# Vector-engine reordering in attention, and moved waits and row-index copy in the expert block pipeline

A Trainium2 kernel in raw Bass, reviewed for correctness before it was run.

## The reference

~~~python
import numpy as np
import jax
import jax.numpy as jnp
def _softmax(x, axis=-1):
    return jax.nn.softmax(x, axis=axis)
def _gelu(x):
    return jax.nn.gelu(x, approximate=True)
def _silu(x):
    return jax.nn.silu(x)
def _sigmoid(x):
    return jax.nn.sigmoid(x)
def _layernorm(x, axis=-1, eps=1e-05):
    m = jnp.mean(x, axis=axis, keepdims=True)
    v = jnp.var(x, axis=axis, keepdims=True)
    return (x - m) / jnp.sqrt(v + eps)
def _scatter_add(tgt, idx, src, axis=0):
    return tgt.at[idx].add(src)
def _segment_sum(src, seg, n):
    return jax.ops.segment_sum(src, seg, n)
kernel_name = 'mk_xattn_seq_d1_seqx_r8_bf12a1'
def setup_inputs(seed: int=0):
    np.random.seed(seed)
    _w = jnp.asarray
    def _rec_inputs():
        import jax
        import jax.numpy as jnp
        _rk = jax.random.key(seed)
        x = -0.0002928 + 1 * jax.random.normal(jax.random.fold_in(_rk, 1), (32, 128, 128), jnp.float32)
        _lenS = 128 - jax.random.randint(jax.random.fold_in(_rk, 7), (32,), 0, max(1, 128 // 4) + 1, jnp.int32)
        _lenS2 = 120 - jax.random.randint(jax.random.fold_in(_rk, 8), (32,), 0, max(1, 120 // 4) + 1, jnp.int32)
        _ctx_1024P = jax.random.normal(jax.random.fold_in(_rk, 11), (32, 16, 128), jnp.float32)
        _ctx_1024c = jax.random.dirichlet(jax.random.fold_in(_rk, 511), 0.3 * jnp.ones((16,), jnp.float32), (32, 120))
        _ctx_1024t = jnp.einsum('bsk,bkd->bsd', _ctx_1024c, _ctx_1024P)
        _ctx_1024t = _ctx_1024t * jax.lax.rsqrt(jnp.mean(jnp.square(_ctx_1024t)) + 1e-12) * 0.953939
        ctx_1024 = -1.39393e-06 + 0.999914 * (_ctx_1024t + 0.3 * jax.random.normal(jax.random.fold_in(_rk, 611), (32, 120, 128), jnp.float32))
        return (x, ctx_1024)
    x, ctx_1024 = _rec_inputs()
    def _L0_xattn_setup():
        import jax, jax.numpy as jnp
        import numpy as np
        B, S, SE, D, H, FF, E, K = (2, 256, 256, 128, 16, 512, 8, 2)
        HD = D // H
        def _layernorm(x, g, b):
            m = x.mean(-1, keepdims=True)
            v = ((x - m) ** 2).mean(-1, keepdims=True)
            return (x - m) / jnp.sqrt(v + 1e-05) * g + b
        def _attn(q_in, k_in, v_in, wq, bq, wk, bk, wv, bv, wo, bo, causal):
            Bq, Sq, Dm = q_in.shape
            Sk = k_in.shape[1]
            Q = (q_in @ wq + bq).reshape(Bq, Sq, H, HD)
            Kp = (k_in @ wk + bk).reshape(Bq, Sk, H, HD)
            V = (v_in @ wv + bv).reshape(Bq, Sk, H, HD)
            scores = jnp.einsum('bqhd,bkhd->bhqk', Q, Kp) / jnp.sqrt(jnp.float32(HD))
            if causal:
                mask = jnp.tril(jnp.ones((Sq, Sk), bool))
                scores = jnp.where(mask, scores, -jnp.inf)
            a = jax.nn.softmax(scores, axis=-1)
            o = jnp.einsum('bhqk,bkhd->bqhd', a, V).reshape(Bq, Sq, Dm)
            return o @ wo + bo
        def _moe(x, rw, rb, w1, b1, w2, b2):
            T = x.shape[0] * x.shape[1]
            xf = x.reshape(T, D)
            router_weights = jax.nn.softmax(xf @ rw + rb, axis=-1)
            topw, topi = jax.lax.top_k(router_weights, K)
            topw = jax.nn.softmax(topw, axis=-1)
            combine = jnp.zeros((T, E), xf.dtype).at[jnp.arange(T)[:, None], topi].add(topw)
            h = jax.nn.gelu(jnp.einsum('td,edf->etf', xf, w1) + b1[:, None, :], approximate=False)
            eo = jnp.einsum('etf,efd->etd', h, w2) + b2[:, None, :]
            out = jnp.einsum('etd,te->td', eo, combine)
            return out.reshape(x.shape)
        key = jax.random.key(seed)
        ks = jax.random.split(key, 32)
        w = lambda k, shape: jax.random.normal(k, shape, jnp.float32) * 0.02
        inp = {'x': jax.random.normal(ks[0], (B, S, D), jnp.float32), 'encoder_output': jax.random.normal(ks[1], (B, SE, D), jnp.float32), 'sa_wq': w(ks[2], (D, D)), 'sa_bq': jnp.zeros((D,), jnp.float32), 'sa_wk': w(ks[3], (D, D)), 'sa_bk': jnp.zeros((D,), jnp.float32), 'sa_wv': w(ks[4], (D, D)), 'sa_bv': jnp.zeros((D,), jnp.float32), 'sa_wo': w(ks[5], (D, D)), 'sa_bo': jnp.zeros((D,), jnp.float32), 'ca_wq': w(ks[6], (D, D)), 'ca_bq': jnp.zeros((D,), jnp.float32), 'ca_wk': w(ks[7], (D, D)), 'ca_bk': jnp.zeros((D,), jnp.float32), 'ca_wv': w(ks[8], (D, D)), 'ca_bv': jnp.zeros((D,), jnp.float32), 'ca_wo': w(ks[9], (D, D)), 'ca_bo': jnp.zeros((D,), jnp.float32), 'ln1_g': jnp.ones((D,), jnp.float32), 'ln1_b': jnp.zeros((D,), jnp.float32), 'ln2_g': jnp.ones((D,), jnp.float32), 'ln2_b': jnp.zeros((D,), jnp.float32), 'ln3_g': jnp.ones((D,), jnp.float32), 'ln3_b': jnp.zeros((D,), jnp.float32), 'router_w': w(ks[10], (D, E)), 'router_b': jnp.zeros((E,), jnp.float32), 'e_w1': w(ks[11], (E, D, FF)), 'e_b1': jnp.zeros((E, FF), jnp.float32), 'e_w2': w(ks[12], (E, FF, D)), 'e_b2': jnp.zeros((E, D), jnp.float32)}
        return inp
    _L0_xattn_all = _L0_xattn_setup()
    _L0_xattn_in = {k: v for k, v in _L0_xattn_all.items() if k in ('sa_wq', 'sa_bq', 'sa_wk', 'sa_bk', 'sa_wv', 'sa_bv', 'sa_wo', 'sa_bo', 'ca_wq', 'ca_bq', 'ca_wk', 'ca_bk', 'ca_wv', 'ca_bv', 'ca_wo', 'ca_bo', 'ln1_g', 'ln1_b', 'ln2_g', 'ln2_b', 'ln3_g', 'ln3_b', 'router_w', 'router_b', 'e_w1', 'e_b1', 'e_w2', 'e_b2')}
    del _L0_xattn_all
    return {'x': x, 'ctx_1024': ctx_1024, 'L0_xattn_sa_wq': _L0_xattn_in['sa_wq'], 'L0_xattn_sa_bq': _L0_xattn_in['sa_bq'], 'L0_xattn_sa_wk': _L0_xattn_in['sa_wk'], 'L0_xattn_sa_bk': _L0_xattn_in['sa_bk'], 'L0_xattn_sa_wv': _L0_xattn_in['sa_wv'], 'L0_xattn_sa_bv': _L0_xattn_in['sa_bv'], 'L0_xattn_sa_wo': _L0_xattn_in['sa_wo'], 'L0_xattn_sa_bo': _L0_xattn_in['sa_bo'], 'L0_xattn_ca_wq': _L0_xattn_in['ca_wq'], 'L0_xattn_ca_bq': _L0_xattn_in['ca_bq'], 'L0_xattn_ca_wk': _L0_xattn_in['ca_wk'], 'L0_xattn_ca_bk': _L0_xattn_in['ca_bk'], 'L0_xattn_ca_wv': _L0_xattn_in['ca_wv'], 'L0_xattn_ca_bv': _L0_xattn_in['ca_bv'], 'L0_xattn_ca_wo': _L0_xattn_in['ca_wo'], 'L0_xattn_ca_bo': _L0_xattn_in['ca_bo'], 'L0_xattn_ln1_g': _L0_xattn_in['ln1_g'], 'L0_xattn_ln1_b': _L0_xattn_in['ln1_b'], 'L0_xattn_ln2_g': _L0_xattn_in['ln2_g'], 'L0_xattn_ln2_b': _L0_xattn_in['ln2_b'], 'L0_xattn_ln3_g': _L0_xattn_in['ln3_g'], 'L0_xattn_ln3_b': _L0_xattn_in['ln3_b'], 'L0_xattn_router_w': _L0_xattn_in['router_w'], 'L0_xattn_router_b': _L0_xattn_in['router_b'], 'L0_xattn_e_w1': _L0_xattn_in['e_w1'], 'L0_xattn_e_b1': _L0_xattn_in['e_b1'], 'L0_xattn_e_w2': _L0_xattn_in['e_w2'], 'L0_xattn_e_b2': _L0_xattn_in['e_b2']}
def reference(x, ctx_1024, L0_xattn_sa_wq, L0_xattn_sa_bq, L0_xattn_sa_wk, L0_xattn_sa_bk, L0_xattn_sa_wv, L0_xattn_sa_bv, L0_xattn_sa_wo, L0_xattn_sa_bo, L0_xattn_ca_wq, L0_xattn_ca_bq, L0_xattn_ca_wk, L0_xattn_ca_bk, L0_xattn_ca_wv, L0_xattn_ca_bv, L0_xattn_ca_wo, L0_xattn_ca_bo, L0_xattn_ln1_g, L0_xattn_ln1_b, L0_xattn_ln2_g, L0_xattn_ln2_b, L0_xattn_ln3_g, L0_xattn_ln3_b, L0_xattn_router_w, L0_xattn_router_b, L0_xattn_e_w1, L0_xattn_e_b1, L0_xattn_e_w2, L0_xattn_e_b2):
    import jax
    import jax.numpy as jnp
    def _L0_xattn_ref(x, encoder_output, sa_wq, sa_bq, sa_wk, sa_bk, sa_wv, sa_bv, sa_wo, sa_bo, ca_wq, ca_bq, ca_wk, ca_bk, ca_wv, ca_bv, ca_wo, ca_bo, ln1_g, ln1_b, ln2_g, ln2_b, ln3_g, ln3_b, router_w, router_b, e_w1, e_b1, e_w2, e_b2):
        import jax, jax.numpy as jnp
        import numpy as np
        B, S, SE, D, H, FF, E, K = (2, 256, 256, 128, 16, 512, 8, 2)
        HD = D // H
        def _layernorm(x, g, b):
            m = x.mean(-1, keepdims=True)
            v = ((x - m) ** 2).mean(-1, keepdims=True)
            return (x - m) / jnp.sqrt(v + 1e-05) * g + b
        def _attn(q_in, k_in, v_in, wq, bq, wk, bk, wv, bv, wo, bo, causal):
            Bq, Sq, Dm = q_in.shape
            Sk = k_in.shape[1]
            Q = (q_in @ wq + bq).reshape(Bq, Sq, H, HD)
            Kp = (k_in @ wk + bk).reshape(Bq, Sk, H, HD)
            V = (v_in @ wv + bv).reshape(Bq, Sk, H, HD)
            scores = jnp.einsum('bqhd,bkhd->bhqk', Q, Kp) / jnp.sqrt(jnp.float32(HD))
            if causal:
                mask = jnp.tril(jnp.ones((Sq, Sk), bool))
                scores = jnp.where(mask, scores, -jnp.inf)
            a = jax.nn.softmax(scores, axis=-1)
            o = jnp.einsum('bhqk,bkhd->bqhd', a, V).reshape(Bq, Sq, Dm)
            return o @ wo + bo
        def _moe(x, rw, rb, w1, b1, w2, b2):
            T = x.shape[0] * x.shape[1]
            xf = x.reshape(T, D)
            router_weights = jax.nn.softmax(xf @ rw + rb, axis=-1)
            topw, topi = jax.lax.top_k(router_weights, K)
            topw = jax.nn.softmax(topw, axis=-1)
            combine = jnp.zeros((T, E), xf.dtype).at[jnp.arange(T)[:, None], topi].add(topw)
            h = jax.nn.gelu(jnp.einsum('td,edf->etf', xf, w1) + b1[:, None, :], approximate=False)
            eo = jnp.einsum('etf,efd->etd', h, w2) + b2[:, None, :]
            out = jnp.einsum('etd,te->td', eo, combine)
            return out.reshape(x.shape)
        x = _layernorm(x + _attn(x, x, x, sa_wq, sa_bq, sa_wk, sa_bk, sa_wv, sa_bv, sa_wo, sa_bo, True), ln1_g, ln1_b)
        x = _layernorm(x + _attn(x, encoder_output, encoder_output, ca_wq, ca_bq, ca_wk, ca_bk, ca_wv, ca_bv, ca_wo, ca_bo, False), ln2_g, ln2_b)
        x = _layernorm(x + _moe(x, router_w, router_b, e_w1, e_b1, e_w2, e_b2), ln3_g, ln3_b)
        return x
    x = _L0_xattn_ref(x, ctx_1024, L0_xattn_sa_wq, L0_xattn_sa_bq, L0_xattn_sa_wk, L0_xattn_sa_bk, L0_xattn_sa_wv, L0_xattn_sa_bv, L0_xattn_sa_wo, L0_xattn_sa_bo, L0_xattn_ca_wq, L0_xattn_ca_bq, L0_xattn_ca_wk, L0_xattn_ca_bk, L0_xattn_ca_wv, L0_xattn_ca_bv, L0_xattn_ca_wo, L0_xattn_ca_bo, L0_xattn_ln1_g, L0_xattn_ln1_b, L0_xattn_ln2_g, L0_xattn_ln2_b, L0_xattn_ln3_g, L0_xattn_ln3_b, L0_xattn_router_w, L0_xattn_router_b, L0_xattn_e_w1, L0_xattn_e_b1, L0_xattn_e_w2, L0_xattn_e_b2)
    return x
_drawn_inputs = setup_inputs
def setup_inputs(seed=0):
    import zlib
    import numpy as np
    out = dict(_drawn_inputs(seed))
    spreads = {'L0_xattn_sa_bq': (0.0, 0.8),
     'L0_xattn_sa_bk': (0.0, 2.0),
     'L0_xattn_sa_bv': (0.0, 0.273),
     'L0_xattn_sa_bo': (0.0, 0.1),
     'L0_xattn_ca_bq': (0.0, 2.0),
     'L0_xattn_ca_bk': (0.0, 2.0),
     'L0_xattn_ca_bv': (0.0, 0.313),
     'L0_xattn_ca_bo': (0.0, 0.1),
     'L0_xattn_ln1_g': (1.0, 0.2),
     'L0_xattn_ln1_b': (0.0, 0.1),
     'L0_xattn_ln2_g': (1.0, 0.2),
     'L0_xattn_ln2_b': (0.0, 0.1),
     'L0_xattn_ln3_g': (1.0, 0.2),
     'L0_xattn_ln3_b': (0.0, 0.1),
     'L0_xattn_router_b': (0.0, 0.1),
     'L0_xattn_e_b1': (0.0, 0.516),
     'L0_xattn_e_b2': (0.0, 0.1)}
    factors = {'L0_xattn_sa_wq': 8.0,
     'L0_xattn_sa_wk': 8.0,
     'L0_xattn_sa_wv': 4.606,
     'L0_xattn_ca_wq': 8.0,
     'L0_xattn_ca_wk': 8.0}
    for name, (base, spread) in spreads.items():
        noise = np.random.default_rng([zlib.crc32(name.encode()), seed]).standard_normal(out[name].shape)
        drawn = base * np.exp(spread * noise) if base else spread * noise
        out[name] = jnp.asarray(drawn.astype(out[name].dtype))
    for name, factor in factors.items():
        out[name] = (out[name] * factor).astype(out[name].dtype)
    return out
~~~

## The kernel before

This version passed the check below.

Parts that the change does not touch are left out, as marked.

~~~python
import concourse.bass as bass
from concourse import mybir
from contextlib import ExitStack
fp32 = mybir.dt.float32
bf16 = mybir.dt.bfloat16
ALU = mybir.AluOpType
ACT = mybir.ActivationFunctionType
AX = mybir.AxisListType
B, SQ, SK, D, H = 32, 128, 120, 128, 16
HD = D // H
GB = 4
G = B // GB
HB = GB // 2
NT = GB * SQ
NU = H // 4
NP = H // 2
SLOTS = 6
ROWS = 2 * SLOTS * HD
SHIFT = 3
EPS = 1e-5
SCORE_SCALE = 1.0 / float(HD) ** 0.5
MASKED = -1e30
SELF, CROSS = 0, 1
KEYS = (SQ, SK)
# ... lines 25 to 49 left out
def attention(nc, ctx, t, x2_all, banks):
    sb = lambda n, s, d=fp32: ctx.enter_context(nc.sbuf_tensor(n, s, d))
    both = lambda n, s, d=fp32: [sb(f"{n}_self", s, d), sb(f"{n}_cross", s, d)]
    sem = lambda n: ctx.enter_context(nc.semaphore(n))
# ... lines 54 to 90 left out
    VALUES, SUMS, ROWS_OUT = slice(0, 128), slice(128, 256), slice(256, 384)
    q_dram = [nc.dram_tensor(f"q_dram{k}", (H, 3 * HD, NT), bf16, kind="Internal").ap() for k in (SELF, CROSS)]
    k_dram = [nc.dram_tensor(f"k_dram{k}", (H, 3 * HD, GB * KEYS[k]), bf16, kind="Internal").ap() for k in (SELF, CROSS)]
    m_dram = [nc.dram_tensor(f"m_dram{k}", (SHIFT * H, NT), bf16, kind="Internal").ap() for k in (SELF, CROSS)]
# ... lines 95 to 116 left out
    pvs_done = sems("pvs_done")
    recip_done, heads_done = sems("recip_done"), sems("heads_done")
    y_done = sems("y_done")
    sum_done, stats_done, aggr_done = sems("sum_done"), sems("stats_done"), sems("aggr_done")
# ... lines 121 to 148 left out
    ALL_LOADS = 16 * len(loads)
    CONSTS = 9
    @block.sync
    def _(sp):
# ... lines 153 to 163 left out
        def stage(kind, g):
# ... lines 165 to 177 left out
            if exists(g + 1):
                n = g + 1
                KT = GB * KEYS[kind]
# ... lines 181 to 211 left out
    def _(pe):
        pe.wait_ge(const_in, ALL_LOADS)
        pe.wait_ge(consts, CONSTS)
        def turn_shift(kind, g, half, clear):
            clear()
            wait_apart(pe, m_split[kind], 2 * g + half + 1, passed)
            for b in range(half * HB, (half + 1) * HB):
                out = m1[0:SHIFT * H, :].bitcast(bf16)[:, b * SQ:(b + 1) * SQ]
                last = nc.tensor.transpose(out, max_parts[kind][:, b].rearrange("p r h -> p (r h)"), ident_b[:])
            last.then_inc(m_turned[kind], 1)
        def stage(kind, g):
            nk, ng = behind(kind, g)
# ... lines 224 to 242 left out
            for b in range(GB):
                nat = (kind, g, GB - 1) if b == 0 else (nk, ng, b - 1)
                nat_before = (kind, g, GB - 2) if b == 0 else (kind, g, GB - 1) if b == 1 else (nk, ng, b - 2)
                last = (kind, g, b - 1) if b >= 1 else (pk, pg, GB - 1)
                for u in range(NU):
                    if main:
# ... lines 249 to 285 left out
                    if u == 0 and exists(ago[1]):
                        k_, g_, b_ = ago
                        wait(pe, heads_done[k_], 4 * g_ + b_ + 1)
                        nc.tensor.matmul(o_bank[b_ % 2][:, ROWS_OUT], heads_t[:, b_ % 2],
                                         wo[k_][:], start=True, stop=True).then_inc(y_done[k_], 1)
                    if u in (1, 2) and exists(last[1]):
                        k_, g_, b_ = last
                        keys = KEYS[k_]
                        if u == 1:
# ... lines 295 to 298 left out
                            if b_ == 0:
                                wait(pe, v_copied[k_], g_ + 1)
                            if (w := two_batches_ago(*last)) is not None:
                                wait(pe, sum_done[w[0]], 4 * w[1] + w[2] + 1)
                        for c in range(4):
                            for j in range(4):
                                lhs = (v_wide[k_][0:keys, b_, j, 32 * c:32 * c + 32] if u == 1
                                       else head_ones[0:keys, 32 * c:32 * c + 32])
                                mm = nc.tensor.matmul(o_bank[b_ % 2][32 * j:32 * j + 32, VALUES if u == 1 else SUMS], lhs,
                                                      probs[0:keys, b_ % 2, 4 * j + c], start=c == 0, stop=c == 3)
                        if u == 2:
                            mm.then_inc(pvs_done[k_], 1)
                    if (b, u) == (1, 0) and main:
                        turn_shift(kind, g, 1, lambda: m1_clear(0))
# ... lines 313 to 334 left out
                    if (b, u) == (2, 1) and exists(g + 1):
                        KT = GB * KEYS[kind]
# ... lines 337 to 348 left out
    def _(act):
# ... lines 350 to 362 left out
        def stage(kind, g):
# ... lines 364 to 366 left out
            for b in range(GB):
                for u in range(NU):
                    if exists(g):
                        if u == 0 and (w := two_batches_ago(kind, g, b)) is not None:
                            wait(act, pvs_done[w[0]], 4 * w[1] + w[2] + 1)
                        wait(act, t_done[kind], 16 * g + 4 * b + u + 1)
                        nc.scalar.activation(probs[0:keys, b % 2, 4 * u:4 * u + 4].rearrange("p h q -> p (h q)"),
# ... lines 374 to 380 left out
                        wait(act, z_turned, pg + 1)
                        nc.scalar.activation(x1_t[:], m1[:], ACT.Identity, bias=ln_b_col[:], scale=ln_g_col[:]).then_inc(x1_copied, 1)
                    if (b, u) == (2, 1) and exists(g + 1):
                        wait(act, k_done[kind], g + 2)
                        wait(act, qk_stored[kind], 16 * 6 * (g + 1))
                        nc.scalar.activation(k_parts[kind][:, 0, 0:GB * keys], m1[:, 0:GB * keys], ACT.Identity,
                                             bias=bk[kind][:]).then_inc(k_first[kind], 1)
                    if (b, u) == (2, 3) and exists(g + 1):
                        wait(act, q_done[kind], g + 2)
                        nc.scalar.activation(q_parts[kind][:, 0, :], m0[:], ACT.Identity, bias=bq[kind][:]).then_inc(q_first[kind], 1)
                    if (b, u) == (3, 0) and exists(ng):
                        copy_shift(nk, ng, 0)
        stages(act, stage)
    @block.vector
    def _(dve):
        nc.vector.memset(q_diag[SELF][:].rearrange("p a c t -> p (a c t)").bitcast(fp32), 0.0).then_inc(consts, 1)
        for kind in (SELF, CROSS):
            nc.vector.memset(k_pack[kind][96:128].rearrange("p a t -> p (a t)"), 1.0).then_inc(consts, 1)
        dve.wait_ge(const_in, ALL_LOADS)
        def stage(kind, g):
            nk, ng = behind(kind, g)
            pk, pg = before(kind, g)
            for b in range(GB):
                nat = (kind, g, GB - 1) if b == 0 else (nk, ng, b - 1)
                last = (kind, g, b - 1) if b >= 1 else (pk, pg, GB - 1)
                ago = (kind, g, b - 2) if b >= 2 else (pk, pg, b + 2)
                for u in range(NU):
                    if exists(nat[1]):
                        k_, g_, b_ = nat
                        keys = KEYS[k_]
                        wait(dve, nat_done[k_], 16 * g_ + 4 * b_ + u + 1)
                        nc.vector.tensor_reduce(row_max[k_][:, b_, 4 * u:4 * u + 4],
                                                n_bank[u % 2][:, 0:4 * keys].rearrange("p (h k) -> p h k", h=4),
                                                AX.X, ALU.max, negate=True).then_inc(max_done[k_], 1)
                    if u == 0 and exists(ago[1]):
                        k_, g_, b_ = ago
                        wait(dve, y_done[k_], 4 * g_ + b_ + 1)
                        if b_ == 0:
                            wait(dve, resid_done[k_], g_ + 1)
                        nc.vector.tensor_tensor(summed[k_][:, b_], o_bank[b_ % 2][:, ROWS_OUT],
                                                resid[k_][:, b_], ALU.add).then_inc(sum_done[k_], 1)
                    if u == 1 and exists(ago[1]):
                        k_, g_, b_ = ago
                        wait(dve, sum_done[k_], 4 * g_ + b_ + 1)
                        nc.vector.bn_stats(stats[k_][:, b_], summed[k_][:, b_]).then_inc(stats_done[k_], 1)
                        wait_apart(dve, stats_done[k_], 4 * g_ + b_ + 1, passed)
                        nc.vector.bn_aggr(mean_var[k_][:, b_], stats[k_][:, b_]).then_inc(aggr_done[k_], 1)
                    if (b, u) == (1, 1) and exists(ng):
                        keys = KEYS[nk]
                        wait(dve, v_done[nk], ng + 1)
                        for j in range(GB):
                            out = v_wide[nk][0:keys, j].rearrange("p j (c r) -> p j c r", r=40)[:, :, :, 0:HD]
                            op = nc.vector.tensor_tensor(out, m0[0:keys, j * D:(j + 1) * D].rearrange("p (j c i) -> p j c i", j=4, i=HD),
                                                         bv_rows[nk][0:keys].rearrange("p (j c i) -> p j c i", j=4, i=HD), ALU.add)
                        op.then_inc(v_copied[nk], 1)
                    if (b, u) == (1, 3) and exists(pg):
                        wait(dve, rstd_done[pk], pg + 1)
                        for j in range(GB):
                            op = nc.vector.tensor_scalar(z[pk][:, j], summed[pk][:, j], mean_var[pk][:, j, 0:1], rstd[pk][:, j:j + 1],
                                                         ALU.subtract, ALU.mult)
                        op.then_inc(z_done[pk], 1)
                    if (b, u) == (2, 2) and exists(g + 1):
                        KT = GB * KEYS[kind]
                        wait(dve, k_first[kind], g + 2)
                        nc.vector.scalar_tensor_tensor(k_res[:, 0:KT], m1[:, 0:KT], bk[kind][:], k_parts[kind][:, 0, 0:KT], ALU.add,
                                                       ALU.subtract).then_inc(k_rest[kind], 1)
                    if (b, u) == (3, 0) and exists(g + 1):
                        wait(dve, q_first[kind], g + 2)
                        nc.vector.scalar_tensor_tensor(q_res[:], m0[:], bq[kind][:], q_parts[kind][:, 0, :], ALU.add,
                                                       ALU.subtract).then_inc(q_rest[kind], 1)
                    if u == 3 and exists(last[1]):
                        k_, g_, b_ = last
                        wait(dve, pvs_done[k_], 4 * g_ + b_ + 1)
                        nc.vector.reciprocal(recip[:, b_ % 2], o_bank[b_ % 2][:, SUMS]).then_inc(recip_done[k_], 1)
                        wait(dve, recip_done[k_], 4 * g_ + b_ + 1)
                        nc.vector.tensor_tensor(heads_t[:, b_ % 2], o_bank[b_ % 2][:, VALUES], recip[:, b_ % 2],
                                                ALU.mult).then_inc(heads_done[k_], 1)
        stages(dve, stage)
    @block.gpsimd
    def _(pool):
        nc.gpsimd.memset(ident[:], 0.0).then_inc(const_step, 1)
        nc.gpsimd.memset(mask[:].rearrange("p h k -> p (h k)"), 0.0).then_inc(const_step, 1)
        nc.gpsimd.memset(head_ones[:], 0.0).then_inc(const_step, 1)
        nc.gpsimd.memset(minus_half[:], -0.5)
        for kind in (SELF, CROSS):
            nc.gpsimd.memset(v_wide[kind][:].rearrange("p b j c -> p (b j c)"), 0.0).then_inc(consts, 1)
        pool.wait_ge(const_step, 3)
        nc.gpsimd.affine_select(out=ident[:], in_=ident[:], compare_op=ALU.not_equal, fill=1.0, base=0,
                                pattern=[[-1, 128]], channel_multiplier=1).then_inc(const_step, 1)
        nc.gpsimd.affine_select(out=mask[:], in_=mask[:], compare_op=ALU.is_ge, fill=MASKED, base=0,
                                pattern=[[0, 4], [-1, SQ]], channel_multiplier=1).then_inc(consts, 1)
        nc.gpsimd.memset(head_ones[:].rearrange("p (c r) -> p c r", r=40)[:, :, 0:HD], 1.0).then_inc(consts, 1)
        pool.wait_ge(const_step, 4)
        nc.gpsimd.tensor_copy(ident_b[:], ident[:]).then_inc(consts, 1)
        nc.gpsimd.memset(q_diag[CROSS][:].rearrange("p a c t -> p (a c t)").bitcast(fp32), 0.0).then_inc(consts, 1)
        pool.wait_ge(const_in, ALL_LOADS)
        nc.gpsimd.tensor_tensor(res_rows[:], ln_b_rows[SELF][:], bo_rows[CROSS][:], ALU.add).then_inc(const_step, 1)
        pool.wait_ge(const_step, 5)
        def split_shift(kind, g, half):
            hb = slice(half * HB, (half + 1) * HB)
            parts, rest = max_parts[kind][:, hb], max_rest
            wait_apart(pool, max_done[kind], 16 * g + 8 * (half + 1), passed)
            nc.gpsimd.tensor_copy(parts[:, :, 0], row_max[kind][:, hb]).then_inc(m_part[kind], 1)
            wait_apart(pool, m_part[kind], 3 * (2 * g + half) + 1, passed)
# ... lines 485 to 496 left out
        def stage(kind, g):
            nk, ng = behind(kind, g)
            pk, pg = before(kind, g)
            for b in range(GB):
                for u in range(NU):
# ... lines 502 to 517 left out
                    if (b, u) == (2, 0) and pk == CROSS and exists(pg):
                        wait_apart(pool, z_done[CROSS], pg + 1, passed)
                        wait_apart(pool, x2_done, pg, passed)
                        nc.gpsimd.tensor_tensor(zg[CROSS][:], z[CROSS][:], rows(ln_g_rows[CROSS]), ALU.mult).then_inc(zg_done[CROSS], 1)
                        wait_apart(pool, zg_done[CROSS], pg + 1, passed)
                        nc.gpsimd.tensor_tensor(x2_all[:, bass.ds(pg * GB, GB), :], zg[CROSS][:], rows(ln_b_rows[CROSS]), ALU.add).then_inc(x2_done, 1)
                    if (b, u) == (2, 2) and kind == SELF and exists(ng):
                        wait_apart(pool, z_done[SELF], ng + 1, passed)
                        wait_apart(pool, sum_done[CROSS], 4 * ng, passed)
                        wait_apart(pool, resid_done[CROSS], ng, passed)
                        nc.gpsimd.tensor_tensor(zg[SELF][:], z[SELF][:], rows(ln_g_rows[SELF]), ALU.mult).then_inc(zg_done[SELF], 1)
                        wait_apart(pool, zg_done[SELF], ng + 1, passed)
                        nc.gpsimd.tensor_tensor(resid[CROSS][:], zg[SELF][:], rows(res_rows), ALU.add).then_inc(resid_done[CROSS], 1)
# ... lines 531 to 538 left out
E_, FF, TOPK = 8, 512, 2
FC = FF // 128
TOK = B * SQ
NTILE = TOK // 128
BLK = 256
RS = TOK + BLK
NULL_ROW = E_ * RS
ROW = D + 1
BLOCKS = TOPK * TOK // BLK + E_ - 1
SPARE = BLOCKS - TOPK * TOK // BLK
TRASH = TOPK * TOK
PADS = E_ + SPARE
def routing(nc, ctx, t, x2_all, weights, counts_tab, rows_dram, banks):
    sb = lambda n, s, d=fp32: ctx.enter_context(nc.sbuf_tensor(n, s, d))
    sem = lambda n: ctx.enter_context(nc.semaphore(n))
    i32 = mybir.dt.int32
    block_expert, block_row = counts_tab
    rw, rb_rows = sb("rw", [D, E_]), sb("rb_rows", [128, E_])
# ... lines 557 to 567 left out
    w1 = {n: sb(f"r_{n}", [128, GB]) for n in ("top", "total", "inv", "best", "first", "best_b", "first_b", "gap", "egap", "den", "inv2", "slot_a", "slot_b")}
    id_base = sb("r_id_base", [128, TOPK, GB], i32)
    chosen = sb("r_chosen", [128, GB, E_], bf16)
    run = sb("r_run", [128, GB + 1, E_])
    slot = sb("r_slot", [128, TOPK, GB], i32)
    m0, m1, m2 = banks
    step, const_in, consts = sem("r_step"), sem("r_const_in"), sem("r_consts")
# ... lines 575 to 581 left out
    CONSTS = 7
# ... lines 583 to 588 left out
    bexp2 = sb("r_bexp2", [1, BLOCKS]); brow3 = sb("r_brow3", [1, BLOCKS])
    pad_at = sb("r_pad_at", [1, E_]); pad_row = sb("r_pad_row", [1, E_], i32)
    def rep(ap, n=E_):
        return ap.unsqueeze(2).to_broadcast([128, GB, n])
    def rows(ap):
        return ap.unsqueeze(1).to_broadcast([128, GB, E_])
    with nc.Block() as block:
# ... lines 596 to 609 left out
        def _(pool):
# ... lines 611 to 622 left out
            nc.gpsimd.iota(row_id[:], [[TOK, TOPK], [128, GB]], base=0, channel_multiplier=1, allow_small_or_imprecise_dtypes=True).then_inc(consts, 1)
            nc.gpsimd.iota(pad[:, :, :, D:ROW].bitcast(i32), [[BLK, PADS], [128, BLK // 128], [0, 1]], base=TRASH, channel_multiplier=1)
            nc.gpsimd.iota(jt[:], [[BLK, 16]], base=0, channel_multiplier=0, allow_small_or_imprecise_dtypes=True)
            nc.gpsimd.affine_select(out=tri[:], in_=tri[:], compare_op=ALU.is_ge, fill=0.0, base=0,
# ... lines 627 to 629 left out
            with pool.Fori(0, G) as g:
                wait_apart(pool, staged, g + 1, passed)
                for k in range(TOPK):
                    op = nc.gpsimd.iota(stage[:, k, :, D:ROW].bitcast(i32), [[128, GB], [0, 1]], base=k * TOK, channel_multiplier=1)
                op.then_inc(ids_done, 1)
                wait_apart(pool, ids_done, 2 * g + 1, passed)
                wait_apart(pool, base_done, g + 1, passed)
                nc.gpsimd.tensor_tensor(stage[:, :, :, D].bitcast(i32), stage[:, :, :, D].bitcast(i32), id_base[:], ALU.add).then_inc(ids_done, 1)
                wait_apart(pool, ids_done, 2 * g + 2, passed)
                nc.gpsimd.tensor_scalar(id_base[:], id_base[:], NT, None, ALU.add).then_inc(base_done, 1)
# ... lines 640 to 661 left out
        def _(act):
            with act.Fori(0, G) as g:
# ... lines 664 to 673 left out
                nc.scalar.activation(w1["egap"][:], w1["gap"][:], ACT.Exp).then_inc(gap_exped, 1)
        @block.vector
        def _(dve):
            v = nc.vector
            v.memset(run[:, GB], 0.0)
            v.memset(id_base[:], 0).then_inc(base_done, 1)
            dve.wait_ge(const_in, 32)
            dve.wait_ge(consts, CONSTS)
            STEPS = 27
            with dve.Fori(0, G) as g:
# ... lines 684 to 693 left out
                link(v.tensor_reduce(w1["total"][:], w8["expo"][:], AX.X, ALU.add))
                link(v.reciprocal(w1["inv"][:], w1["total"][:]))
                link(v.tensor_tensor(w8["prob"][:], w8["expo"][:], rep(w1["inv"][:]), ALU.mult))
                link(v.tensor_reduce(w1["best"][:], w8["prob"][:], AX.X, ALU.max))
                link(v.tensor_tensor(w8["equal"][:], w8["prob"][:], rep(w1["best"][:]), ALU.is_equal))
                link(v.tensor_tensor(w8["sel"][:], w8["equal"][:], rows(first_weight[:]), ALU.mult))
                link(v.tensor_reduce(w1["first"][:], w8["sel"][:], AX.X, ALU.max))
                link(v.tensor_tensor(w8["one_a"][:], w8["sel"][:], rep(w1["first"][:]), ALU.is_equal))
                link(v.scalar_tensor_tensor(w8["prob_b"][:], w8["one_a"][:], -2.0, w8["prob"][:], ALU.mult, ALU.add))
                link(v.tensor_reduce(w1["best_b"][:], w8["prob_b"][:], AX.X, ALU.max))
                v.tensor_tensor(w1["gap"][:], w1["best_b"][:], w1["best"][:], ALU.subtract).then_inc(gap_done, 1)
                link(v.tensor_tensor(w8["equal_b"][:], w8["prob_b"][:], rep(w1["best_b"][:]), ALU.is_equal))
                link(v.tensor_tensor(w8["sel_b"][:], w8["equal_b"][:], rows(first_weight[:]), ALU.mult))
                link(v.tensor_reduce(w1["first_b"][:], w8["sel_b"][:], AX.X, ALU.max))
                link(v.tensor_tensor(w8["one_b"][:], w8["sel_b"][:], rep(w1["first_b"][:]), ALU.is_equal))
                v.tensor_tensor(chosen[:], w8["one_a"][:], w8["one_b"][:], ALU.add).then_inc(chosen_done, 1)
                dve.wait_ge(gap_exped, g + 1)
                link(v.tensor_scalar(w1["den"][:], w1["egap"][:], 1.0, None, ALU.add))
                link(v.reciprocal(w1["inv2"][:], w1["den"][:]))
                v.tensor_copy(weights[:, 0, bass.ds(g * GB, GB)], w1["inv2"][:])
                v.tensor_tensor(weights[:, 1, bass.ds(g * GB, GB)], w1["egap"][:], w1["inv2"][:], ALU.mult)
                dve.wait_ge(counted, g + 1)
                link(v.tensor_copy(run[:, 0], run[:, GB]))
# ... lines 717 to 719 left out
                link(v.tensor_tensor(w8["pos"][:], w8["pos"][:], rows(region[:]), ALU.add))
                v.tensor_tensor(w8["pick_a"][:], w8["pos"][:], w8["one_a"][:], ALU.mult)
                link(v.tensor_tensor(w8["pick_b"][:], w8["pos"][:], w8["one_b"][:], ALU.mult))
                v.tensor_reduce(w1["slot_a"][:], w8["pick_a"][:], AX.X, ALU.add)
                link(v.tensor_reduce(w1["slot_b"][:], w8["pick_b"][:], AX.X, ALU.add))
# ... lines 725 to 737 left out
            then(v.tensor_reduce(nb[:], nb3[:], AX.X, ALU.add))
            then(v.tensor_tensor(end3[:], tri[:], nb[:].unsqueeze(1).to_broadcast([1, E_, E_]), ALU.mult))
            then(v.tensor_reduce(end[:], end3[:], AX.X, ALU.add))
            then(v.tensor_tensor(start[:], end[:], nb[:], ALU.subtract))
# ... lines 742 to 744 left out
            then(v.tensor_tensor(inside[:], reached[:], past[:], ALU.subtract))
            then(v.scalar_tensor_tensor(base8[:], start[:], -float(BLK), region[0:1], ALU.mult, ALU.add))
            then(v.scalar_tensor_tensor(at8[:], jb[:], float(BLK), many(base8[:]), ALU.mult, ALU.add))
            then(v.tensor_tensor(at8b[:], at8[:], inside[:], ALU.mult))
            v.tensor_reduce(brow[:], at8b[:], AX.X, ALU.add)
            v.tensor_reduce(used[:], inside[:], AX.X, ALU.add)
            then(v.tensor_reduce(bexp[:], past[:], AX.X, ALU.add))
            then(v.tensor_scalar(used0[:], used[:], -1.0, 1.0, ALU.mult, ALU.add))
            then(v.scalar_tensor_tensor(spare[:], jb[:, :, 0], end[:, E_ - 1:E_], used0[:], ALU.subtract, ALU.mult))
            then(v.tensor_scalar(spare2[:], spare[:], float(BLK), None, ALU.mult))
            then(v.scalar_tensor_tensor(brow2[:], used0[:], float(NULL_ROW), spare2[:], ALU.mult, ALU.add))
            then(v.tensor_tensor(brow3[:], brow2[:], brow[:], ALU.add))
            then(v.tensor_scalar(bexp2[:], bexp[:], float(E_ - 1), None, ALU.min))
            v.tensor_copy(block_row[:], brow3[:])
            then(v.tensor_copy(block_expert[:], bexp2[:]))
def experts(nc, ctx, t, x2_all, weights, counts_tab, rows_dram, out, banks):
    sb = lambda n, s, d=fp32: ctx.enter_context(nc.sbuf_tensor(n, s, d))
    sem = lambda n: ctx.enter_context(nc.semaphore(n))
    i32 = mybir.dt.int32
    block_expert, block_row = counts_tab
    two = lambda n, s, d=fp32: [sb(f"{n}{i}", s, d) for i in range(2)]
    w1 = two("w1_", [D, FF])
    w2 = sb("w2_all", [128, E_, FC, D])
    b1 = sb("b1_all", [128, E_, FC])
    b2 = sb("b2_all", [128, E_, D])
    ident = sb("ident_e", [128, 128])
    xr = two("x_rows", [128, BLK // 128, ROW])
    xt = two("x_t", [D, BLK])
    hid = two("hidden", [128, FC, BLK])
    res = two("result", [128, BLK // 128, D])
    where = two("where", [128, BLK // 128], i32)
    const_in, consts = sem("e_const_in"), sem("e_consts")
    passed = sem("e_passed")
    ident_zero = sem("e_ident_zero")
    w1_in = [sem(f"w1_in{i}") for i in range(2)]
    x_in = [sem(f"rows_in{i}") for i in range(2)]
    x_turned, x_copied, up_done, gelu_done, down_done, res_done, where_done, placed = (sem(f"e_{n}") for n in (
        "x_turned", "x_copied", "up_done", "gelu_done", "down_done", "res_done", "where_done", "placed"))
    xb, hb, yb = banks
    result_dram = nc.dram_tensor("result_dram", (TRASH + PADS * BLK, D), fp32, kind="Internal").ap()
    def blocks(engine, body):
        with engine.Fori(0, BLOCKS - 1, 2) as j:
            body(j, 0)
            body(j + 1, 1)
        body(BLOCKS - 1, (BLOCKS - 1) % 2)
    assert BLOCKS % 2 == 1
    NT2 = BLK // 128
    with nc.Block() as block:
        @block.sync
        def _(sp):
            sp.dma_start(w2[:], t["L0_xattn_e_w2"].rearrange("e (c p) d -> p e c d", p=128)).then_inc(const_in, 16)
            sp.dma_start(b1[:], t["L0_xattn_e_b1"].rearrange("e (c p) -> p e c", p=128),
                         allow_slow_non_contiguous=True).then_inc(const_in, 16)
            sp.dma_start(b2[:], t["L0_xattn_e_b2"].partition_broadcast(128)).then_inc(const_in, 16)
            def body(j, i):
                wait(sp, up_done, FC * (j - 1))
                wait(sp, where_done, j - 1)
                e = sp.value_load(block_expert[0:1, bass.ds(j, 1)], min_val=0, max_val=E_ - 1)
                at = sp.value_load(block_row[0:1, bass.ds(j, 1)], min_val=0, max_val=NULL_ROW + (SPARE - 1) * BLK)
                sp.dma_start(w1[i][:], t["L0_xattn_e_w1"][bass.ds(e, 1)].rearrange("a d f -> d (a f)")).then_inc(w1_in[i], 16)
                sp.dma_start(xr[i][:], rows_dram[bass.ds(at, BLK)].rearrange("(a p) r -> p a r", p=128)).then_inc(x_in[i], 16)
            body(0, 0)
            body(1, 1)
            with sp.Fori(2, BLOCKS - 1, 2) as j:
                body(j, 0)
                body(j + 1, 1)
            body(BLOCKS - 1, 0)
        @block.tensor
        def _(pe):
            pe.wait_ge(const_in, 48)
            pe.wait_ge(consts, 1)
            def turn(j, n, i):
                pe.wait_ge(x_in[i], 16 * (n + 1))
                wait(pe, x_copied, j - 1)
                for a in range(NT2):
                    mm = nc.tensor.transpose(xb[i][:, a * 128:(a + 1) * 128], xr[i][:, a, 0:D], ident[:])
                mm.then_inc(x_turned, 1)
            def up(j, n, i):
                pe.wait_ge(w1_in[i], 16 * (n + 1))
                pe.wait_ge(x_copied, j + 1)
                for c in range(FC):
                    if c % 2 == 0:
                        wait(pe, gelu_done, FC * (j - 2) + c + 2)
                    nc.tensor.matmul(hb[2 * i + c // 2][:, c % 2 * BLK:(c % 2 + 1) * BLK], w1[i][:, c * 128:(c + 1) * 128], xt[i][:],
                                     start=True, stop=True).then_inc(up_done, 1)
            def down(j, i):
                e = pe.value_load(block_expert[0:1, bass.ds(j, 1)], min_val=0, max_val=E_ - 1)
                pe.wait_ge(gelu_done, FC * (j + 1))
                wait(pe, res_done, j - 1)
                for a in range(NT2):
                    for c in range(FC):
                        mm = nc.tensor.matmul(yb[i][:, a * D:(a + 1) * D], hid[i][:, c, a * 128:(a + 1) * 128],
                                              w2[:, bass.ds(e, 1), c, :].rearrange("p a d -> p (a d)"), start=c == 0, stop=c == FC - 1)
                mm.then_inc(down_done, 1)
            turn(0, 0, 0)
# ... lines 840 to 851 left out
                up(2 * n + 2, n + 1, 0)
                down(2 * n + 1, 1)
            down(BLOCKS - 1, 0)
        @block.scalar
        def _(act):
            act.wait_ge(const_in, 48)
            def body(j, i):
                e = act.value_load(block_expert[0:1, bass.ds(j, 1)], min_val=0, max_val=E_ - 1)
                for c in range(FC):
                    act.wait_ge(up_done, FC * j + c + 1 if c % 2 else FC * j + c + 2)
                    if c == 0:
                        wait(act, down_done, j - 1)
                    nc.scalar.activation(hid[i][:, c, :], hb[2 * i + c // 2][:, c % 2 * BLK:(c % 2 + 1) * BLK], ACT.Gelu,
                                         bias=b1[:, bass.ds(e, 1), c]).then_inc(gelu_done, 1)
            body(0, 0)
            body(1, 1)
            with act.Fori(2, BLOCKS - 1, 2) as j:
                body(j, 0)
                body(j + 1, 1)
            body(BLOCKS - 1, 0)
        @block.vector
        def _(dve):
            dve.wait_ge(const_in, 48)
            def copy_x(j, i):
                dve.wait_ge(x_turned, j + 1)
                wait(dve, up_done, FC * (j - 1))
                nc.vector.tensor_copy(xt[i][:], xb[i][:, 0:BLK]).then_inc(x_copied, 1)
                wait(dve, placed, 16 * NT2 * (j - 1))
                nc.vector.tensor_copy(where[i][:], xr[i][:, :, D].bitcast(i32)).then_inc(where_done, 1)
            def finish(j, i):
                e = dve.value_load(block_expert[0:1, bass.ds(j, 1)], min_val=0, max_val=E_ - 1)
                dve.wait_ge(down_done, j + 1)
                wait(dve, placed, 16 * NT2 * (j - 1))
                nc.vector.tensor_tensor(res[i][:], yb[i][:, 0:NT2 * D].rearrange("p (a d) -> p a d", d=D),
                                        b2[:, bass.ds(e, 1), :].to_broadcast([128, NT2, D]), ALU.add).then_inc(res_done, 1)
            copy_x(0, 0)
            copy_x(1, 1)
            finish(0, 0)
            copy_x(2, 0)
            finish(1, 1)
            with dve.Fori(1, BLOCKS // 2) as n:
                copy_x(2 * n + 1, 1)
                finish(2 * n, 0)
                copy_x(2 * n + 2, 0)
                finish(2 * n + 1, 1)
            finish(BLOCKS - 1, 0)
        @block.gpsimd
        def _(pool):
            nc.gpsimd.memset(ident[:], 0.0).then_inc(ident_zero, 1)
            pool.wait_ge(ident_zero, 1)
            nc.gpsimd.affine_select(out=ident[:], in_=ident[:], compare_op=ALU.not_equal, fill=1.0, base=0,
                                    pattern=[[-1, 128]], channel_multiplier=1).then_inc(consts, 1)
            def body(j, i):
                wait_apart(pool, res_done, j + 1, passed)
                wait_apart(pool, where_done, j + 1, passed)
                for a in range(NT2):
                    nc.gpsimd.indirect_dma_start(result_dram, bass.IndirectOffsetOnAxis(ap=where[i][:, a:a + 1], axis=0),
                                                 res[i][:, a, :], None).then_inc(placed, 16)
            body(0, 0)
            body(1, 1)
            with pool.Fori(2, BLOCKS - 1, 2) as j:
                body(j, 0)
                body(j + 1, 1)
            body(BLOCKS - 1, 0)
            pool.wait_ge(placed, 16 * NT2 * BLOCKS)
    with ExitStack() as c2:
        sb = lambda n, s, d=fp32: c2.enter_context(nc.sbuf_tensor(n, s, d))
        sem = lambda n: c2.enter_context(nc.semaphore(n))
# ... lines 920 to 929 left out
        with nc.Block() as block:
            @block.sync
            def _(sp):
# ... lines 933 to 946 left out
                for i in range(2):
                    sp.wait_ge(stored[i], 16 * G // 2)
            @block.vector
            def _(dve):
                v = nc.vector
                def norm(g):
                    i = g % 2
                    dve.wait_ge(rs_done, g + 1)
                    for j in range(GB):
                        op = v.tensor_scalar(zt[i][:, j], summed[i][:, j], mv[i][:, j, 0:1], rs[i][:, j:j + 1], ALU.subtract, ALU.mult)
                    op.then_inc(z_done, 1)
                for g in range(G):
                    i = g % 2
                    dve.wait_ge(f_in[i], 32 * (g // 2 + 1))
                    for j in range(GB):
                        op = v.scalar_tensor_tensor(part[i][:, j], y[i][:, 0, j], weights[:, 0, GB * g + j:GB * g + j + 1],
                                                    x2_all[:, GB * g + j], ALU.mult, ALU.add).then_inc(part_done, 1)
                    for j in range(GB):
                        dve.wait_ge(part_done, GB * g + j + 1)
                        v.scalar_tensor_tensor(summed[i][:, j], y[i][:, 1, j], weights[:, 1, GB * g + j:GB * g + j + 1],
                                               part[i][:, j], ALU.mult, ALU.add).then_inc(sum_done, 1)
                    for j in range(GB):
                        dve.wait_ge(sum_done, GB * g + j + 1)
# ... lines 970 to 978 left out
            def _(pool):
# ... lines 980 to 982 left out
                for g in range(G):
# ... lines 984 to 988 left out
                    wait_apart(pool, z_done, g + 1, passed)
                    nc.gpsimd.tensor_tensor(zg[i][:], zt[i][:], rr(g_rows), ALU.mult).then_inc(zg_done, 1)
                    wait_apart(pool, zg_done, g + 1, passed)
                    if g >= 2:
                        pool.wait_ge(stored[i], 16 * (g // 2))
                    nc.gpsimd.tensor_tensor(outt[i][:], zg[i][:], rr(b_rows), ALU.add).then_inc(o_done, 1)
def decoder_layer(nc, t, out):
    with ExitStack() as ctx:
        banks = [ctx.enter_context(nc.psum_tensor(f"bank{i}", [128, 512], fp32)) for i in range(8)]
        x2_all = ctx.enter_context(nc.sbuf_tensor("x2_all", [128, NTILE, D], fp32))
        weights = ctx.enter_context(nc.sbuf_tensor("weights", [128, TOPK, NTILE], fp32))
        tables = [ctx.enter_context(nc.sbuf_tensor(n, [1, BLOCKS], mybir.dt.int32)) for n in ("block_expert", "block_row")]
        rows_dram = nc.dram_tensor("rows_dram", (NULL_ROW + SPARE * BLK, ROW), fp32, kind="Internal").ap()
# ... lines 1002 to 1007 left out
def kernel(**inputs):
# ... lines 1009 to 1014 left out
    for name, a in inputs.items():
        a = _np.ascontiguousarray(a)
        arrays[f"in_{name}"] = a
        t[name] = nc.dram_tensor(f"in_{name}", a.shape, _mybir.dt.from_np(a.dtype), kind="ExternalInput").ap()
    out = nc.dram_tensor("out", (B, SQ, D), _mybir.dt.float32, kind="ExternalOutput").ap()
# ... lines 1020 to 1023 left out
~~~

## The change

The change takes waiting off the critical streams. In attention, the vector engine normalises a finished batch's heads before the fourth row-max reduction of the step, so the output projection can start sooner. In the expert phase, the sync engine reads the block's expert and row before it waits, and it waits for the row indices only before the row load, so weights prefetch earlier. The copy of destination row numbers moves from `copy_x` to the end of `finish`, where the wait on `placed` already protects the result buffer, so one wait serves both buffers.

~~~diff
--- before.py
+++ after.py
@@ -404,8 +404,15 @@
                 nat = (kind, g, GB - 1) if b == 0 else (nk, ng, b - 1)
                 last = (kind, g, b - 1) if b >= 1 else (pk, pg, GB - 1)
                 ago = (kind, g, b - 2) if b >= 2 else (pk, pg, b + 2)
                 for u in range(NU):
+                    if u == 3 and exists(last[1]):
+                        k_, g_, b_ = last
+                        wait(dve, pvs_done[k_], 4 * g_ + b_ + 1)
+                        nc.vector.reciprocal(recip[:, b_ % 2], o_bank[b_ % 2][:, SUMS]).then_inc(recip_done[k_], 1)
+                        wait(dve, recip_done[k_], 4 * g_ + b_ + 1)
+                        nc.vector.tensor_tensor(heads_t[:, b_ % 2], o_bank[b_ % 2][:, VALUES], recip[:, b_ % 2],
+                                                ALU.mult).then_inc(heads_done[k_], 1)
                     if exists(nat[1]):
                         k_, g_, b_ = nat
                         keys = KEYS[k_]
                         wait(dve, nat_done[k_], 16 * g_ + 4 * b_ + u + 1)
@@ -447,15 +454,8 @@
                     if (b, u) == (3, 0) and exists(g + 1):
                         wait(dve, q_first[kind], g + 2)
                         nc.vector.scalar_tensor_tensor(q_res[:], m0[:], bq[kind][:], q_parts[kind][:, 0, :], ALU.add,
                                                        ALU.subtract).then_inc(q_rest[kind], 1)
-                    if u == 3 and exists(last[1]):
-                        k_, g_, b_ = last
-                        wait(dve, pvs_done[k_], 4 * g_ + b_ + 1)
-                        nc.vector.reciprocal(recip[:, b_ % 2], o_bank[b_ % 2][:, SUMS]).then_inc(recip_done[k_], 1)
-                        wait(dve, recip_done[k_], 4 * g_ + b_ + 1)
-                        nc.vector.tensor_tensor(heads_t[:, b_ % 2], o_bank[b_ % 2][:, VALUES], recip[:, b_ % 2],
-                                                ALU.mult).then_inc(heads_done[k_], 1)
         stages(dve, stage)
     @block.gpsimd
     def _(pool):
         nc.gpsimd.memset(ident[:], 0.0).then_inc(const_step, 1)
@@ -796,13 +796,13 @@
             sp.dma_start(b1[:], t["L0_xattn_e_b1"].rearrange("e (c p) -> p e c", p=128),
                          allow_slow_non_contiguous=True).then_inc(const_in, 16)
             sp.dma_start(b2[:], t["L0_xattn_e_b2"].partition_broadcast(128)).then_inc(const_in, 16)
             def body(j, i):
-                wait(sp, up_done, FC * (j - 1))
-                wait(sp, where_done, j - 1)
                 e = sp.value_load(block_expert[0:1, bass.ds(j, 1)], min_val=0, max_val=E_ - 1)
                 at = sp.value_load(block_row[0:1, bass.ds(j, 1)], min_val=0, max_val=NULL_ROW + (SPARE - 1) * BLK)
+                wait(sp, up_done, FC * (j - 1))
                 sp.dma_start(w1[i][:], t["L0_xattn_e_w1"][bass.ds(e, 1)].rearrange("a d f -> d (a f)")).then_inc(w1_in[i], 16)
+                wait(sp, where_done, j - 1)
                 sp.dma_start(xr[i][:], rows_dram[bass.ds(at, BLK)].rearrange("(a p) r -> p a r", p=128)).then_inc(x_in[i], 16)
             body(0, 0)
             body(1, 1)
             with sp.Fori(2, BLOCKS - 1, 2) as j:
@@ -875,16 +875,15 @@
             def copy_x(j, i):
                 dve.wait_ge(x_turned, j + 1)
                 wait(dve, up_done, FC * (j - 1))
                 nc.vector.tensor_copy(xt[i][:], xb[i][:, 0:BLK]).then_inc(x_copied, 1)
-                wait(dve, placed, 16 * NT2 * (j - 1))
-                nc.vector.tensor_copy(where[i][:], xr[i][:, :, D].bitcast(i32)).then_inc(where_done, 1)
             def finish(j, i):
                 e = dve.value_load(block_expert[0:1, bass.ds(j, 1)], min_val=0, max_val=E_ - 1)
                 dve.wait_ge(down_done, j + 1)
                 wait(dve, placed, 16 * NT2 * (j - 1))
                 nc.vector.tensor_tensor(res[i][:], yb[i][:, 0:NT2 * D].rearrange("p (a d) -> p a d", d=D),
                                         b2[:, bass.ds(e, 1), :].to_broadcast([128, NT2, D]), ALU.add).then_inc(res_done, 1)
+                nc.vector.tensor_copy(where[i][:], xr[i][:, :, D].bitcast(i32)).then_inc(where_done, 1)
             copy_x(0, 0)
             copy_x(1, 1)
             finish(0, 0)
             copy_x(2, 0)
~~~

## The check

The check is the build for the chip, then a run in the instruction-level simulator with its race detector on. The run must end, and the outputs must be finite and agree with the reference within bounds. The ways it can end:

A. it passes
B. a data race: two accesses to the same memory (SBUF, PSUM or DRAM) that nothing orders, a PSUM bank conflict among them
C. a semaphore race: a wait that different increments can meet, or an increment or clear that is not ordered with a wait and can change what the wait sees
D. deadlock or hang: instructions wait on each other for ever, whether the build finds the cycle, the simulator stops, or the run times out
E. NaN or inf turns up in an output or on the way
F. wrong values: finite, but they differ from the reference by more than the check allows
G. a read of memory that was never written or still holds another tile's data, or an access out of bounds
H. the build refuses the kernel: no space, an operand or instruction that the hardware rules do not allow, or a check of the builder such as low-precision accumulation
I. the chip stops the program with an error

## The review, before the run

**Attention order.** At `u == 3` the vector engine now waits for `pvs_done` of `last` before its reduction. PE raises that count at `u == 2` of the same `b`. Up to that point the visible PE code needs only vector work from `u <= 2` or earlier steps. `turn_shift(kind, g, 1, ...)` sits at (1,0) and needs maxima from (0,3), which follow PE's (0,2). No cycle is visible.

`o_bank` is still protected. The `y` matmul waits `heads_done`, and the next batch of that parity waits `sum_done`. `recip` and `heads_t` keep their waits and alternate by `b_ % 2`. Safe.

**SP loads.** `w1[i]` is still loaded after `up_done >= FC * (j - 1)`, so every matmul of block j-2 has read it. `xr[i]` is loaded after that wait and after `where_done >= j - 1`, which covers both readers of block j-2. The tables behind `value_load` are finished before this phase. Safe.

**Late `where` copy and deadlock.** Rows of block j now wait for `finish(j-2)`.
- The vector order is `copy_x(j-1)`, `finish(j-2)`, `copy_x(j)`, so that side has no cycle.
- PE must not run `turn(j)` before `down(j-2)`. Some PE lines are hidden. The visible tail `up(2 * n + 2, ...)`, `down(2 * n + 1, 1)` fits turn, up, down per block, which is safe. The other order would hang.

**`where` and `xr` data.** The late copy reads `xr[i]` long after `x_turned`. The reload waits `where_done`. Pool waits for both `res_done` and `where_done`. Shapes and the `bitcast(i32)` are unchanged.

**`placed`, the least trusted place.** One semaphore counts all scatters. Each block adds 2 x 16 = 32, and pool never waits for an earlier scatter before issuing the next.

Before the change, `copy_x(j+1)` ran between `finish(j-1)` and `finish(j)` and waited `placed >= 32 * j`. At that moment exactly blocks 0..j-1 had been released, 32 * j increments in all. Every wait therefore needed the full count of everything issued. The wait in `finish(j)` for 32 * (j-1) was already satisfied.

The change deletes the `copy_x` wait, so the wait in `finish` now carries the ordering alone. Take `finish(2)`, which waits `placed >= 32`:
- `finish(0)` released block 0's two scatters.
- `finish(1)` waits for nothing, since its threshold is 0, and releases block 1's two scatters.
- `copy_x(3)` no longer touches `placed`.
- Up to 64 increments from four DMAs can then be in flight against a threshold of 32.

Sixteen increments from block 0 plus sixteen from block 1 satisfy that wait while a scatter of block 0 is still reading `res[0]` and `where[0]`. `finish(2)` overwrites both. The same holds for every later j: blocks j-2 and j-1 are both outstanding at threshold 32 * (j-1).

The Trainium skill's DMA page ("DMA: Bandwidth & Descriptors") says that DMAs in flight on one shared semaphore can fill each other's count, and that sharing a queue does not order their completion. It asks for one semaphore per in-flight slot. The rest of this phase follows that with `x_in[i]`, `w1_in[i]`, `f_in[i]` and `stored[i]`; `placed` has no such split.

A detector that treats DMA completions as unordered should report the wait itself as ambiguous. A detector that models the pool queue as FIFO would let it pass. The values would probably still be right in a timed run, because a scatter is short against a block's compute.

**Numerics.** Same operations and operands throughout; no new uninitialised read, no new allocation.

A 17%, B 8%, C 64%, D 7%, E 0.5%, F 1%, G 1%, H 1%, I 0.5%.

Forecast: C

## The result

The version failed with a semaphore race.

~~~text
SemaphoreRace: DVE (I-7146) waits for semaphore $226 e_placed >= 32, which can be met by Pool (I-6514) (incremented it to 16), Pool (I-6517) (incremented it to 32) and also by Pool (I-6522) (incremented it to 48), Pool (I-6525) (incremented it to 64): on hardware the wait may pass after either.
~~~

## The repair

A later version passed the same check. Against the failing version:

~~~diff
--- before.py
+++ after.py
@@ -772,20 +772,21 @@
     xt = two("x_t", [D, BLK])
     hid = two("hidden", [128, FC, BLK])
     res = two("result", [128, BLK // 128, D])
     where = two("where", [128, BLK // 128], i32)
     const_in, consts = sem("e_const_in"), sem("e_consts")
     passed = sem("e_passed")
     ident_zero = sem("e_ident_zero")
     w1_in = [sem(f"w1_in{i}") for i in range(2)]
     x_in = [sem(f"rows_in{i}") for i in range(2)]
-    x_turned, x_copied, up_done, gelu_done, down_done, res_done, where_done, placed = (sem(f"e_{n}") for n in (
-        "x_turned", "x_copied", "up_done", "gelu_done", "down_done", "res_done", "where_done", "placed"))
+    x_turned, x_copied, up_done, gelu_done, down_done, res_done, where_done = (sem(f"e_{n}") for n in (
+        "x_turned", "x_copied", "up_done", "gelu_done", "down_done", "res_done", "where_done"))
+    placed = [sem(f"e_placed{i}") for i in range(2)]
     xb, hb, yb = banks
     result_dram = nc.dram_tensor("result_dram", (TRASH + PADS * BLK, D), fp32, kind="Internal").ap()
     def blocks(engine, body):
         with engine.Fori(0, BLOCKS - 1, 2) as j:
             body(j, 0)
             body(j + 1, 1)
         body(BLOCKS - 1, (BLOCKS - 1) % 2)
     assert BLOCKS % 2 == 1
     NT2 = BLK // 128
@@ -870,55 +871,56 @@
                 body(j + 1, 1)
             body(BLOCKS - 1, 0)
         @block.vector
         def _(dve):
             dve.wait_ge(const_in, 48)
             def copy_x(j, i):
                 dve.wait_ge(x_turned, j + 1)
                 wait(dve, up_done, FC * (j - 1))
                 nc.vector.tensor_copy(xt[i][:], xb[i][:, 0:BLK]).then_inc(x_copied, 1)
-            def finish(j, i):
+            def finish(j, n, i):
                 e = dve.value_load(block_expert[0:1, bass.ds(j, 1)], min_val=0, max_val=E_ - 1)
                 dve.wait_ge(down_done, j + 1)
-                wait(dve, placed, 16 * NT2 * (j - 1))
+                wait(dve, placed[i], 16 * NT2 * n)
                 nc.vector.tensor_tensor(res[i][:], yb[i][:, 0:NT2 * D].rearrange("p (a d) -> p a d", d=D),
                                         b2[:, bass.ds(e, 1), :].to_broadcast([128, NT2, D]), ALU.add).then_inc(res_done, 1)
                 nc.vector.tensor_copy(where[i][:], xr[i][:, :, D].bitcast(i32)).then_inc(where_done, 1)
             copy_x(0, 0)
             copy_x(1, 1)
-            finish(0, 0)
+            finish(0, 0, 0)
             copy_x(2, 0)
-            finish(1, 1)
+            finish(1, 0, 1)
             with dve.Fori(1, BLOCKS // 2) as n:
                 copy_x(2 * n + 1, 1)
-                finish(2 * n, 0)
+                finish(2 * n, n, 0)
                 copy_x(2 * n + 2, 0)
-                finish(2 * n + 1, 1)
-            finish(BLOCKS - 1, 0)
+                finish(2 * n + 1, n, 1)
+            finish(BLOCKS - 1, BLOCKS // 2, 0)
         @block.gpsimd
         def _(pool):
             nc.gpsimd.memset(ident[:], 0.0).then_inc(ident_zero, 1)
             pool.wait_ge(ident_zero, 1)
             nc.gpsimd.affine_select(out=ident[:], in_=ident[:], compare_op=ALU.not_equal, fill=1.0, base=0,
                                     pattern=[[-1, 128]], channel_multiplier=1).then_inc(consts, 1)
             def body(j, i):
                 wait_apart(pool, res_done, j + 1, passed)
                 wait_apart(pool, where_done, j + 1, passed)
                 for a in range(NT2):
                     nc.gpsimd.indirect_dma_start(result_dram, bass.IndirectOffsetOnAxis(ap=where[i][:, a:a + 1], axis=0),
-                                                 res[i][:, a, :], None).then_inc(placed, 16)
+                                                 res[i][:, a, :], None).then_inc(placed[i], 16)
             body(0, 0)
             body(1, 1)
             with pool.Fori(2, BLOCKS - 1, 2) as j:
                 body(j, 0)
                 body(j + 1, 1)
             body(BLOCKS - 1, 0)
-            pool.wait_ge(placed, 16 * NT2 * BLOCKS)
+            for i in range(2):
+                pool.wait_ge(placed[i], 16 * NT2 * ((BLOCKS + 1 - i) // 2))
     with ExitStack() as c2:
         sb = lambda n, s, d=fp32: c2.enter_context(nc.sbuf_tensor(n, s, d))
         sem = lambda n: c2.enter_context(nc.semaphore(n))
         y = [sb(f"f_y{i}", [128, TOPK, GB, D]) for i in range(2)]
         part, summed, zt, zg, outt = ([sb(f"f_{n}{i}", [128, GB, D]) for i in range(2)] for n in ("part", "summed", "z", "zg", "out"))
         st, mv = [sb(f"f_st{i}", [128, GB, 6]) for i in range(2)], [sb(f"f_mv{i}", [128, GB, 2]) for i in range(2)]
         ve, rs = [sb(f"f_ve{i}", [128, GB]) for i in range(2)], [sb(f"f_rs{i}", [128, GB]) for i in range(2)]
         g_rows, b_rows, mh = sb("f_g", [128, D]), sb("f_b", [128, D]), sb("f_mh", [128, GB])
         f_in = [sem(f"f_in{i}") for i in range(2)]
~~~

## Why

**The fault.** Every scatter of the expert phase increments one semaphore: the indirect DMA in pool's `body` ends in `.then_inc(placed, 16)`. `NT2` is 256 // 128 = 2, so each block adds 32. The change removed these lines from `copy_x`:

`wait(dve, placed, 16 * NT2 * (j - 1))`
`nc.vector.tensor_copy(where[i][:], xr[i][:, :, D].bitcast(i32)).then_inc(where_done, 1)`

The copy went to `finish`. The wait was dropped, because `finish` already held one with the same expression.

**Why the same expression is not the same wait.** Pool starts block k only after `res_done` and `where_done` have reached k + 1.

- Before the change, `copy_x(j + 1)` ran after `finish(j - 1)` and before `finish(j)`. It waited for 32 * j. Blocks 0 to j - 1 had been released by then, which is 32 * j increments. The threshold equalled everything that could have been issued, so no subset could meet it.
- After the change, on the vector stream only `finish(j)` waits on `placed`, for 32 * (j - 1). Blocks 0 to j - 1 have again been released, so up to 32 * j increments can have been issued. The threshold is one block short.

**The first trip where it shows.**

1. `finish(0, 0)` and `finish(1, 1)` have thresholds of -32 and 0, so nothing on `placed` holds them.
2. They release block 0, whose scatters bring the count to 16 and 32 in issue order, and block 1, whose scatters bring it to 48 and 64.
3. `finish(2 * n, 0)` at n = 1 is `finish(2, 0)`. It waits for 32 * (2 - 1) = 32.

After the change this is the only vector wait on `placed` with threshold 32, so it is the wait the tool names. The four increments in the message, to 16, 32, 48 and 64, are the two scatters of block 0 and the two of block 1. Parts of all four can add up to 32 while block 0 is unfinished. The wait guards `res[0]` and `where[0]`, which block 0's scatters read.

**The repair.** These lines cure it:

- `placed = [sem(f"e_placed{i}") for i in range(2)]` and `.then_inc(placed[i], 16)` give each buffer parity its own count.
- `wait(dve, placed[i], 16 * NT2 * n)` waits for the parity's whole count. At block 2n + i exactly n earlier blocks of that parity have been released, so 32 * n is everything issued on `placed[i]`. The next increments on it cannot come before this `finish` has run.

`BLOCKS` is 32 + 8 - 1 = 39. The last call, `finish(BLOCKS - 1, BLOCKS // 2, 0)`, is block 38 with n = 19, after the nineteen even blocks 0 to 36.

The new parameter `n` and the edited calls carry that number. The closing waits follow from the split: (39 + 1 - i) // 2 gives 20 even and 19 odd blocks.

This is a cure and not a silencing. The wait now means that both scatters of the previous block on this buffer have landed, while the other parity may stay in flight.

**What the repair leaves alone.** The moved `where` copy stays in `finish`, as do the reordered sync waits and the earlier head normalisation in attention. They pass in the later version, so by themselves they are not the fault.

**Not settled.** No run shows a value actually corrupted by the early wait. Keeping one semaphore and waiting for 32 * j in `finish(j)` would also match the issued count by this arithmetic. That form was not run, and it would hold each block behind the scatter just before it.

## On a chip

It could do harm on a chip. The Trainium skill's page "DMA: Bandwidth & Descriptors" says a DMA's increment arrives as separate steps from up to 16 engines that nothing orders, and that DMAs sharing a semaphore have been seen to pass a wait early on trn2; eight engines finishing all four scatters already give 32 while the other eight may still have to read `res[0]`, which `finish(2, 0)` then overwrites. How often the timing would allow it is not shown.

## The review in hindsight

The review named the cause and chose the right letter. The deciding step was to compare the threshold with the number of increments already released, both before and after the change: "Every wait therefore needed the full count of everything issued."

It did not stop at the fact that `finish` held the same expression as the deleted line. It placed the two waits in the order of the vector stream. The one in `copy_x` ran a block ahead, so the same formula there asked for 32 more. From that it worked out `finish(2)`, threshold 32, four scatters and 64 increments, which are the numbers in the tool's message.

It left open whether the detector would treat completions on the pool queue as ordered. The result settles that for these scatters: it does not treat them as ordered. Its worry about a hang through the hidden PE order was stated as a condition, and the passing later version, whose repair does not touch that order, closes it.

## What to carry to other kernels

When a wait on a shared DMA semaphore is removed as a duplicate, write down at each remaining wait both the threshold and the total that can have been issued by then. If the total is larger than the threshold, nothing makes the later DMAs wait for the guarded ones before they are issued, and no earlier wait in that stream has already shown that the guarded DMAs are finished (as the wait in `copy_x` did here before the change), increments of a later DMA can meet the wait in place of the one it was meant for. With two buffers in flight, give each its own semaphore and wait for that buffer's full count, as the Trainium skill's page "DMA: Bandwidth & Descriptors" advises and the repair here does. The same threshold expression at another point of the stream is a different wait.
